# Splitting each recursive-product matmul into two half-width column pieces in the two-level Strassen-style kernel

A Trainium2 kernel in Tile, reviewed for correctness before it was run.

## The reference

~~~python
import numpy as np
import jax
import jax.numpy as jnp
def _softmax(x, axis=-1):
    return jax.nn.softmax(x, axis=axis)
def _gelu(x):
    return jax.nn.gelu(x, approximate=True)
def _silu(x):
    return jax.nn.silu(x)
def _sigmoid(x):
    return jax.nn.sigmoid(x)
def _layernorm(x, axis=-1, eps=1e-5):
    m = jnp.mean(x, axis=axis, keepdims=True)
    v = jnp.var(x, axis=axis, keepdims=True)
    return (x - m) / jnp.sqrt(v + eps)
def _scatter_add(tgt, idx, src, axis=0):
    return tgt.at[idx].add(src)
def _segment_sum(src, seg, n):
    return jax.ops.segment_sum(src, seg, n)
kernel_name = 'mk_rec_standalone_d1_rec_572006'
def setup_inputs(seed: int = 0):
    np.random.seed(seed)
    _w = jnp.asarray
    def _rec_inputs():
        import jax
        import jax.numpy as jnp
        _rk = jax.random.key(seed)
        r_x = -0.000520686 + 1.00062 * jax.random.normal(jax.random.fold_in(_rk, 1), (1024, 512), jnp.float32)
        return r_x
    r_x = _rec_inputs()
    def _L0_rec_setup():
        import jax, jax.numpy as jnp
        import numpy as np
        FEATURE_SIZE = 512
        MODEL_SIZE = 512
        EMBEDDING_SIZE = 64
        BATCH = 4096
        key = jax.random.key(seed)
        k_x, k_w, k_lw, k_lb = jax.random.split(key, 4)
        x = jax.random.normal(k_x, (BATCH, FEATURE_SIZE), dtype=jnp.float32)
        weight = jax.random.uniform(k_w, (EMBEDDING_SIZE, FEATURE_SIZE, MODEL_SIZE), dtype=jnp.float32)
        bound = 1.0 / np.sqrt(FEATURE_SIZE)
        lin_w = jax.random.uniform(k_lw, (MODEL_SIZE, FEATURE_SIZE), dtype=jnp.float32, minval=-bound, maxval=bound)
        lin_b = jax.random.uniform(k_lb, (MODEL_SIZE,), dtype=jnp.float32, minval=-bound, maxval=bound)
        return {'x': x, 'weight': weight, 'lin_w': lin_w, 'lin_b': lin_b}
    _L0_rec_all = _L0_rec_setup()
    _L0_rec_in = {k: v for k, v in _L0_rec_all.items() if k in ('weight', 'lin_w', 'lin_b', )}
    del _L0_rec_all
    return {
        "r_x": r_x,
        "L0_rec_weight": _L0_rec_in["weight"],
        "L0_rec_lin_w": _L0_rec_in["lin_w"],
        "L0_rec_lin_b": _L0_rec_in["lin_b"],
    }
def reference(r_x, L0_rec_weight, L0_rec_lin_w, L0_rec_lin_b):
    import jax
    import jax.numpy as jnp
    def _L0_rec_ref(x, weight, lin_w, lin_b):
        import jax, jax.numpy as jnp
        import numpy as np
        FEATURE_SIZE = 512
        MODEL_SIZE = 512
        EMBEDDING_SIZE = 64
        BATCH = 4096
        out_lin = x @ lin_w.T + lin_b
        xv = jnp.einsum('bf,efm->bem', x, weight)
        zp = jnp.einsum('bf,efm->bem', jnp.square(x), jnp.square(weight))
        interaction = 0.5 * jnp.sum(jnp.square(xv) - zp, axis=1)
        return out_lin + interaction
    y = _L0_rec_ref(r_x, L0_rec_weight, L0_rec_lin_w, L0_rec_lin_b)
    return y
~~~

## The kernel before

This version passed the check below.

~~~python
import heapq
from collections import defaultdict
from contextlib import ExitStack
from types import SimpleNamespace
import concourse.bass as bass
import concourse.tile as tile
from concourse import mybir
from concourse.bass import ts
from concourse._compat import with_exitstack
F32 = mybir.dt.float32
AF = mybir.ActivationFunctionType
ALU = mybir.AluOpType
AX = mybir.AxisListType
P = 128
G = 2
ORDER = (1, 6, 2, 7, 4, 5, 3)
SLOT = {1: 0, 7: 1, 2: 2, 4: 3, 5: 4, 6: 5, 3: 6}
PLACE = {5: -6, 3: -2, 1: 0, 6: 3, 2: 4, 7: 6, 4: 9}
PE, DVE, ACT, POOL, SP = "PE", "DVE", "ACT", "POOL", "SP"
class Plan:
    HOP = 0.18
    def __init__(self):
        self.ops = []
        self.writer = {}
        self.readers = defaultdict(list)
    def add(self, costs, emit, reads=(), writes=(), key=None, land=0.0, both=False):
        op = SimpleNamespace(
            n=len(self.ops), costs=costs, emit=emit, key=key, land=land,
            deps=set(), succ=[], latest=None, end=None, both=both,
        )
        for r in reads:
            if r in self.writer:
                op.deps.add(self.writer[r])
        for w in writes:
            op.deps.update(self.readers[w])
            if w in self.writer:
                op.deps.add(self.writer[w])
        for r in reads:
            self.readers[r].append(op.n)
        for w in writes:
            self.writer[w], self.readers[w] = op.n, []
        op.deps.discard(op.n)
        self.ops.append(op)
    def order(self, spare=4.0):
        ops = self.ops
        chain = sorted((o for o in ops if o.key is not None), key=lambda o: o.key)
        t = 0.0
        for o in chain:
            o.latest = t
            t += o.costs[PE]
        for o in reversed(ops):
            for d in o.deps:
                ops[d].succ.append(o.n)
        waiting = [len(o.succ) for o in ops]
        stack = [o for o in ops if not o.succ]
        while stack:
            o = stack.pop()
            latest = t if o.latest is None else o.latest
            cost = min(o.costs.values()) + o.land + self.HOP
            for x in o.succ:
                latest = min(latest, ops[x].latest - cost)
            o.latest = latest
            for d in o.deps:
                waiting[d] -= 1
                if not waiting[d]:
                    stack.append(ops[d])
        left = [len(o.deps) for o in ops]
        pending = {e: set() for e in (PE, ACT, DVE, POOL, SP)}
        free = dict.fromkeys(pending, 0.0)
        running = dict.fromkeys(pending)
        times = [self.HOP]
        done, late, nxt = [], 0.0, 0
        def release(o):
            for e in o.costs:
                pending[e].add(o.n)
        def ready(o):
            return max([0.0] + [ops[d].end for d in o.deps]) + self.HOP
        def longer(e, by):
            free[e] += by
            running[e].end += by
            heapq.heappush(times, free[e])
            heapq.heappush(times, running[e].end + self.HOP)
        for o in ops:
            if not left[o.n]:
                release(o)
        def pick(e, now):
            if e == PE:
                if nxt < len(chain):
                    o = chain[nxt]
                    if not left[o.n] and ready(o) <= now + 1e-6:
                        return o
                return None
            at = {n: ready(ops[n]) for n in pending[e]}
            for n in sorted((n for n in at if at[n] <= now + 1e-6),
                            key=lambda n: (ops[n].latest, n)):
                o = ops[n]
                if len(o.costs) > 1 and e == DVE and o.latest + late - now > spare:
                    continue
                until = now + o.costs[e]
                if not any(
                    now + 1e-6 < at[u] < until - 0.2
                    and ops[u].latest < o.latest
                    and ops[u].latest + late < until + 0.1
                    for u in at
                ):
                    return o
            return None
        while len(done) < len(ops):
            now = heapq.heappop(times)
            moved = True
            while moved:
                moved = False
                for e in pending:
                    if free[e] > now + 1e-6:
                        continue
                    o = pick(e, now)
                    if o is None:
                        continue
                    moved = True
                    if e == PE:
                        nxt += 1
                        late = max(late, now - o.latest)
                    cost = o.costs[e]
                    if e == DVE and o.both and free[POOL] > now + 0.1:
                        over = free[POOL] - now
                        cost += 0.9 * over
                        longer(POOL, 0.35 * over)
                    elif e == POOL and free[DVE] > now + 0.1 and running[DVE].both:
                        over = free[DVE] - now
                        cost += 0.5 * over
                        longer(DVE, 0.9 * over)
                    free[e] = now + cost
                    running[e] = o
                    o.end = free[e] + o.land
                    heapq.heappush(times, free[e])
                    heapq.heappush(times, o.end + self.HOP)
                    for f in o.costs:
                        pending[f].discard(o.n)
                    done.append((o, e))
                    for x in o.succ:
                        left[x] -= 1
                        if not left[x]:
                            release(ops[x])
        return done
@with_exitstack
def kernel_body(
    ctx: ExitStack,
    tc: tile.TileContext,
    xT: bass.AP,
    weight: bass.AP,
    lin_wT: bass.AP,
    lin_b: bass.AP,
    out: bass.AP,
):
    nc = tc.nc
    NG, NQ, _, NCB, KH, N = weight.shape
    B = xT.shape[1]
    M = out.shape[1]
    NB = B // P
    NK = 2 * KH
    MG = M // NG
    MI = MG // 4
    E = N // MI
    H = B // 2
    Q = B // 4
    sb = ctx.enter_context(tc.tile_pool(name="sb", bufs=1))
    dram = ctx.enter_context(
        tc.tile_pool(name="dram", bufs=1, space=bass.MemoryType.DRAM)
    )
    ps = ctx.enter_context(
        tc.tile_pool(name="ps", bufs=1, space=bass.MemoryType.PSUM)
    )
    ctx.enter_context(tc.manual_schedule())
    buf = {}
    def make(name, shape, pool=sb):
        buf[name] = pool.tile(shape, F32, tag=name, name=name)
        return name
    def ring(tag, n, shape, pool=sb):
        names = [make(f"{tag}_{i}", shape, pool) for i in range(n)]
        state = [0]
        def take():
            state[0] += 1
            return names[(state[0] - 1) % n]
        return take
    half = [P, 2, N]
    for i in range(1, 8):
        make(f"X{i}", [P, 7, Q])
    for q in ("w11", "w12", "w21", "w22a", "w22b", "T1", "T2"):
        for c in range(NCB):
            make(f"{q}.{c}", half)
    for pos in range(4):
        make(f"oa{pos}", half)
        make(f"ob{pos}", half)
    t_ring = {k: ring(f"t{k}", 2, [P, N]) for k in range(1, 5)}
    p5_ring, p53_ring = ring("p5", 2, half), ring("p53", 3, half)
    c_ring, wsq_ring = ring("c", 3, half), ring("wsq", 2, half)
    make("b1", [P, G, N], ps)
    make("b3", [P, G, N], ps)
    b2_ring = ring("b2", 2, [P, G, N], ps)
    acc_ring = ring("acc", 2, [P, NB, MG])
    w2_sum = sb.tile([P, NK, M], F32, tag="w2_sum", name="w2_sum")
    bias = sb.tile([P, M], F32, tag="bias", name="bias_sb")
    acc_dram = dram.tile([P, NB, M], F32, tag="accd", name="accd")
    lin_dram = dram.tile([P, NB, M], F32, tag="lind", name="lind")
    plan = Plan()
    engines = {DVE: nc.vector, POOL: nc.gpsimd}
    PAIR = 1.72
    def two_input(o, a, b, sub, size=1024, psum=False):
        costs = {DVE: 0.08 + 1.06 * size / 1024}
        if not psum:
            costs[POOL] = 0.14 + 2.19 * size / 1024
        def emit(e):
            f = engines[e].tensor_sub if sub else engines[e].tensor_add
            f(o, a, b)
        return costs, emit
    def whole(o, a, b, sub=False, only=None, psum=False):
        costs, emit = two_input(buf[o], buf[a], buf[b], sub, psum=psum)
        plan.add({e: c for e, c in costs.items() if only in (None, e)}, emit, (a, b), (o,),
                 both=not psum)
    def act(o, i, func, reads, writes, cost=1.04):
        def emit(_):
            if func is None:
                nc.scalar.copy(o, i)
            else:
                nc.scalar.activation(o, i, func)
        plan.add({ACT: cost}, emit, reads, writes)
    def reduce(o, i, reads, writes):
        plan.add(
            {DVE: 1.14},
            lambda _: nc.vector.tensor_reduce(
                o, i.rearrange("p a (m e) -> p a m e", e=E), axis=AX.X, op=ALU.add
            ),
            reads, writes,
        )
    def dma(o, i, reads, writes, cost=2.4, land=1.5, queue=nc.sync):
        plan.add({SP: cost}, lambda _: queue.dma_start(o, i), reads, writes, land=land)
    x_src = xT.rearrange("(p k) b -> p k b", k=NK)
    lw_src = lin_wT.rearrange("(p k) m -> p k m", k=NK)
    nc.gpsimd.dma_start(bias, lin_b.partition_broadcast(P))
    for k in range(NK):
        q, r = divmod(k, KH)
        for h in range(2):
            name = f"oa{2 * h + q}"
            dma(buf[name][:, r, :], x_src[:, k, ts(h, H)], (), ((name, r),),
                1.2, 2.0, nc.sync if h == 0 else nc.scalar)
        dma(buf[f"ob{q}"][:, r, :], lw_src[:, k, :], (), ((f"ob{q}", r),), 1.2, 2.0)
    lin_banks = ["b1", "b3", "b2_0", "b2_1"]
    for k in range(NK):
        q, r = divmod(k, KH)
        for g, bank in enumerate(lin_banks):
            h = g // 2
            def emit(_, k=k, q=q, r=r, g=g, h=h, bank=bank):
                for j in range(G):
                    nc.tensor.matmul(
                        buf[bank][:, j, :],
                        buf[f"oa{2 * h + q}"][:, r, ts((g * G + j) % (NB // 2), P)],
                        buf[f"ob{q}"][:, r, :],
                        start=(k == 0),
                        stop=(k == NK - 1),
                    )
            plan.add({PE: PAIR}, emit, ((f"oa{2 * h + q}", r), (f"ob{q}", r)),
                     (bank,), key=-1000 + 4 * k + g)
    for g, bank in enumerate(lin_banks):
        o = ("ob2", "ob3", "c_0", "c_1")[g]
        for j in range(G):
            costs, emit = two_input(buf[o][:, j, :], buf[bank][:, j, :], bias, False, 512, True)
            plan.add(costs, emit, (bank,), ((o, j),))
        dma(lin_dram[:, ts(g, G), :], buf[o], ((o, 0), (o, 1)), (o,))
    def block4(i):
        return buf[f"X{i}"][:, 0:4, :].rearrange("p (k q) b -> p k (q b)", k=2)
    a_buf = {"A11": "oa0", "A12": "oa1", "A21": "oa2", "A22": "oa3"}
    def a_parts(*names):
        return tuple((a_buf[n], r) for n in names if n in a_buf for r in range(KH)) + tuple(
            n for n in names if n not in a_buf
        )
    def a_ap(n):
        return buf[a_buf[n]] if n in a_buf else block4(int(n[1]))
    for i, n in ((1, "A11"), (2, "A12"), (4, "A22")):
        act(block4(i), a_ap(n), None, a_parts(n), (f"X{i}",))
    for i, a, b, sub in ((5, "A21", "A22", 0), (6, "X5", "A11", 1), (7, "A11", "A21", 1), (3, "A12", "X6", 1)):
        costs, emit = two_input(block4(i), a_ap(a), a_ap(b), sub)
        plan.add(costs, emit, a_parts(a, b), (f"X{i}",), both=True)
    for i in ORDER:
        x = buf[f"X{i}"]
        a11, a21, a12, a22 = (x[:, s, :] for s in range(4))
        s1, s2, s4 = (x[:, s, :] for s in range(4, 7))
        for o, a, b, sub in ((s1, a21, a22, 0), (s2, s1, a11, 1), (s4, a12, s2, 1), (a21, a11, a21, 1)):
            costs, emit = two_input(o, a, b, sub, 256)
            plan.add(costs, emit, (f"X{i}",), (f"X{i}",), both=True)
    for n in a_buf.values():
        plan.add({SP: 0.0}, None, (), (n,) + tuple((n, r) for r in range(KH)))
    for n in ("ob0", "ob1", "ob2", "ob3", "c_0", "c_1"):
        plan.add({SP: 0.0}, None, (), (n, (n, 0), (n, 1)))
    QUAD = ("w11", "w12", "w21", "w22")
    def w(g, q):
        return q + "ab"[g % 2] if q == "w22" else q
    def load(g):
        for q in (0, 1, 3, 2):
            for c in range(NCB):
                n = f"{w(g, QUAD[q])}.{c}"
                dma(buf[n], weight[g, q][:, c], (), (n,))
    def outer_sum(g, which):
        o, a, b = {
            1: ("T1", "w12", "w11"),
            2: ("T2", w(g, "w22"), "T1"),
            3: ("w12", w(g, "w22"), "w12"),
            4: ("w21", "w21", "T2"),
        }[which]
        for c in range(NCB):
            whole(f"{o}.{c}", f"{a}.{c}", f"{b}.{c}", True, DVE)
    def w_squares(g, q):
        row, col = divmod(QUAD.index(q), 2)
        for c in range(NCB):
            n, sq = f"{w(g, q)}.{c}", wsq_ring()
            act(buf[sq], buf[n], AF.Square, (n,), (sq,), 1.07)
            m = g * MG + (2 * col + c) * MI
            reduce(w2_sum[:, ts(row, KH), m:m + MI], buf[sq], (sq,), (("w2", row, m),))
    def finish(g, i, n, pos):
        row, col = {2: (0, 0), 3: (0, 1), 4: (1, 0), 5: (1, 1)}[i]
        q, cc = divmod(pos, 2)
        b, m = (row * 2 + q) * G, (col * 2 + cc) * MI
        act(buf[n], buf[n], AF.Square, (n,), (n,), 1.07)
        reduce(buf[acc_name[g]][:, b:b + G, m:m + MI], buf[n], (n,), ((acc_name[g], i, pos),))
    ADDEND = {6: "oa", 2: "oa", 7: "ob", 4: "oa", 3: "ob"}
    TARGET = {1: "oa", 6: "ob", 2: "oa", 7: "oa", 3: "ob"}
    RHS = {1: "w11", 2: "w21", 3: "w22", 4: "w21", 5: "T1", 6: "T2", 7: "w12"}
    acc_name = {}
    acc_parts = [(i, pos) for i in (2, 3, 4, 5) for pos in range(4)]
    def tree(s, g, i):
        r = [f"{w(g, RHS[i])}.{c}" for c in range(NCB)]
        b11, b21, b12, b22 = (buf[r[c]][:, k, :] for c in range(NCB) for k in range(KH))
        t = {k: t_ring[k]() for k in range(1, 5)}
        for k, a, b, reads in (
            (1, b12, b11, (r[0], r[1])),
            (2, b22, buf[t[1]], (r[1], t[1])),
            (3, b22, b12, (r[1],)),
            (4, b21, buf[t[2]], (r[0], t[2])),
        ):
            costs, emit = two_input(buf[t[k]], a, b, True, 512)
            plan.add({POOL: costs[POOL]}, emit, reads, (t[k],))
        rhs = {
            1: (b11, r[0]), 2: (b21, r[0]), 3: (b22, r[1]), 4: (buf[t[4]], t[4]),
            5: (buf[t[1]], t[1]), 6: (buf[t[2]], t[2]), 7: (buf[t[3]], t[3]),
        }
        def product(p, b, first):
            op, name = rhs[p]
            def emit(_):
                for j in range(G):
                    nc.tensor.matmul(
                        buf[b][:, j, :], buf[f"X{i}"][:, SLOT[p], ts(j, P)], op,
                        start=first, stop=True, skip_group_check=True,
                    )
            plan.add({PE: PAIR}, emit, (name, f"X{i}", b), (b,), key=7 * s + PLACE[p])
        def copy(o, b):
            act(buf[o], buf[b], None, (b,), (o,))
        def target(pos):
            return f"{TARGET[i]}{pos}" if i in TARGET else c_ring()
        def outer_psum(b, pos):
            if i == 1:
                copy(f"oa{pos}", b)
            elif i == 5:
                for n in (f"oa{pos}", f"ob{pos}"):
                    whole(n, n, b, psum=True)
                finish(g, i, f"oa{pos}", pos)
            else:
                o = target(pos)
                whole(o, b, f"{ADDEND[i]}{pos}", psum=True)
                if i in (2, 4, 3):
                    finish(g, i, o, pos)
        def outer_sbuf(b, p, pos):
            if i == 1:
                whole(f"oa{pos}", b, p, psum=True)
            elif i == 5:
                whole(p, b, p, psum=True)
                for n in (f"oa{pos}", f"ob{pos}"):
                    whole(n, n, p)
                finish(g, i, f"oa{pos}", pos)
            else:
                a, o = f"{ADDEND[i]}{pos}", target(pos)
                z = p if o == a else o
                whole(z, b, p, psum=True)
                whole(o, z, a)
                if i in (2, 4, 3):
                    finish(g, i, o, pos)
        b2, p5, p53 = b2_ring(), p5_ring(), p53_ring()
        product(5, "b3", True)
        copy(p5, "b3")
        product(3, "b3", False)
        copy(p53, "b3")
        product(1, "b1", True)
        copy(b2, "b1")
        product(6, b2, False)
        outer_sbuf(b2, p53, 1)
        product(2, "b1", False)
        outer_psum("b1", 0)
        product(7, b2, False)
        outer_sbuf(b2, p5, 3)
        product(4, b2, False)
        outer_psum(b2, 2)
    for g in range(NG):
        acc_name[g] = acc_ring()
        load(g)
        outer_sum(g, 1)
        outer_sum(g, 2)
        w_squares(g, "w12")
        for idx, i in enumerate(ORDER):
            if i == 1:
                w_squares(g, "w11")
            if i == 2:
                w_squares(g, "w21")
            if i == 7:
                outer_sum(g, 3)
            if i == 4:
                outer_sum(g, 4)
            if i == 5:
                w_squares(g, "w22")
            tree(7 * g + idx, g, i)
        if g + 1 < NG:
            names = tuple((acc_name[g], *k) for k in acc_parts)
            dma(acc_dram[:, :, ts(g, MG)], buf[acc_name[g]], names, names + (("accd", g),))
    xe = {(h, q): (f"w11.{q}", f"w12.{q}")[h] for h in range(2) for q in range(2)}
    last = acc_name[NG - 1]
    edge = M - MG
    acc_all = ("T2.0", "T2.1", w(NG, "w22") + ".0", w(NG, "w22") + ".1")
    lin_all = ("w21.0", "w21.1", "T1.0", "T1.1")
    for (h, q), n in xe.items():
        dma(buf[n], x_src[:, ts(q, KH), ts(h, H)], (), (n,))
    for g in range(NB // G):
        n, a = lin_all[g], acc_all[g]
        dma(buf[a][:, :, 0:edge], acc_dram[:, ts(g, G), 0:edge],
            tuple(("accd", x) for x in range(NG - 1)), (a,))
        dma(buf[n], lin_dram[:, ts(g, G), :], (), (n,))
    for n in xe.values():
        plan.add(
            {DVE: 1.24},
            lambda _, x=buf[n]: nc.vector.scalar_tensor_tensor(
                x, x, -0.5, x, ALU.mult, ALU.mult
            ),
            (n,), (n,),
        )
    def add_acc(g, lo, hi, a, reads):
        l = buf[lin_all[g]][:, :, lo:hi]
        plan.add(
            {DVE: 0.15 + 1.09 * (hi - lo) / N},
            lambda _: nc.vector.scalar_tensor_tensor(l, a, 0.5, l, ALU.mult, ALU.add),
            reads + (lin_all[g],), (lin_all[g],),
        )
    for g in range(NB // G):
        add_acc(g, 0, edge, buf[acc_all[g]][:, :, 0:edge], (acc_all[g],))
    for g in range(NB // G):
        rows = {0: (2, 3), 1: (4, 5)}[g // 2]
        reads = tuple((last, i, 2 * (g % 2) + c) for i in rows for c in range(2))
        add_acc(g, edge, M, buf[last][:, ts(g, G), :], reads)
    out_dst = out.rearrange("(n p) m -> p n m", p=P)
    w2_parts = tuple(("w2", row, m * MI) for row in range(2) for m in range(M // MI))
    for g, bank in enumerate(("b3", "b1", "b2_0", "b2_1")):
        o = acc_all[g]
        h = g // 2
        for j in range(G):
            def emit(_, bank=bank, g=g, h=h, j=j):
                for k in range(NK):
                    nc.tensor.matmul(
                        buf[bank][:, j, :],
                        buf[xe[h, k // KH]][:, k % KH, ts((g * G + j) % (NB // 2), P)],
                        w2_sum[:, k, :],
                        start=(k == 0), stop=(k == NK - 1),
                    )
            plan.add({PE: 2 * PAIR}, emit, (xe[h, 0], xe[h, 1]) + w2_parts,
                     ((bank, j),) + ((bank,) if j == 0 else ()), key=1e6 + 2 * g + j)
            costs, emit = two_input(
                buf[o][:, j, :], buf[bank][:, j, :], buf[lin_all[g]][:, j, :], False, 512, True
            )
            plan.add(costs, emit, ((bank, j), lin_all[g], o), ((o, "out", j),))
            dma(out_dst[:, g * G + j, :], buf[o][:, j, :], ((o, "out", j),), ())
    for op, engine in plan.order():
        if op.emit:
            op.emit(engine)
def kernel(r_x, L0_rec_weight, L0_rec_lin_w, L0_rec_lin_b):
    import numpy as np
    import concourse.bacc as bacc
    from concourse.bass_utils import run_bass_kernel_spmd
    w = np.asarray(L0_rec_weight)
    n_e, n_f, n_m = w.shape
    p, n_k, width = 128, n_f // 128, 512
    m_in = width // n_e
    groups = n_m // (4 * m_in)
    w = w.reshape(n_e, p, 2, n_k // 2, groups, 2, 2, m_in).transpose(4, 2, 5, 1, 6, 3, 7, 0)
    arrays = {
        "xT": np.ascontiguousarray(np.asarray(r_x).T),
        "weight": np.ascontiguousarray(w).reshape(groups, 4, p, 2, n_k // 2, width),
        "lin_wT": np.ascontiguousarray(np.asarray(L0_rec_lin_w).T),
        "lin_b": np.ascontiguousarray(L0_rec_lin_b),
    }
    nc = bacc.Bacc("TRN2", target_bir_lowering=False, num_devices=1)
    args = [
        nc.dram_tensor(n, a.shape, F32, kind="ExternalInput").ap()
        for n, a in arrays.items()
    ]
    shape = (arrays["xT"].shape[1], arrays["lin_wT"].shape[1])
    args.append(nc.dram_tensor("out", shape, F32, kind="ExternalOutput").ap())
    with tile.TileContext(nc) as tc:
        kernel_body(tc, *args)
    r = run_bass_kernel_spmd(nc, [arrays], core_ids=[0])
    return r.results[0]["out"]
~~~

## The change

The change narrows the moving operand of every matmul in `product` from 512 columns to two passes of 256, using the same stationary block `buf[f"X{i}"][:, SLOT[p], ts(j, P)]` for both halves. Each half writes its own columns of the same PSUM bank, and the two together cover what the single matmul covered. The accumulation flags, the plan's dependencies and the PE order are kept, so the rest of the schedule is untouched.

~~~diff
--- before.py
+++ after.py
@@ -345,12 +345,15 @@
         def product(p, b, first):
             op, name = rhs[p]
             def emit(_):
                 for j in range(G):
-                    nc.tensor.matmul(
-                        buf[b][:, j, :], buf[f"X{i}"][:, SLOT[p], ts(j, P)], op,
-                        start=first, stop=True, skip_group_check=True,
-                    )
+                    for h in range(2):
+                        nc.tensor.matmul(
+                            buf[b][:, j, ts(h, N // 2)],
+                            buf[f"X{i}"][:, SLOT[p], ts(j, P)],
+                            op[:, ts(h, N // 2)],
+                            start=first, stop=True, skip_group_check=True,
+                        )
             plan.add({PE: PAIR}, emit, (name, f"X{i}", b), (b,), key=7 * s + PLACE[p])
         def copy(o, b):
             act(buf[o], buf[b], None, (b,), (o,))
         def target(pos):
~~~

## The check

The check is the build for the chip, then a run in the instruction-level simulator with its race detector on. The run must end, and the outputs must be finite and agree with the reference within bounds. The ways it can end:

A. it passes
B. a data race: two accesses to the same memory (SBUF, PSUM or DRAM) that nothing orders, a PSUM bank conflict among them
C. a semaphore race: a wait that different increments can meet, or an increment or clear that is not ordered with a wait and can change what the wait sees
D. deadlock or hang: instructions wait on each other for ever, whether the build finds the cycle, the simulator stops, or the run times out
E. NaN or inf turns up in an output or on the way
F. wrong values: finite, but they differ from the reference by more than the check allows
G. a read of memory that was never written or still holds another tile's data, or an access out of bounds
H. the build refuses the kernel: no space, an operand or instruction that the hardware rules do not allow, or a check of the builder such as low-precision accumulation
I. the chip stops the program with an error

## The review, before the run

**PSUM written-bits (highest risk).** A slice `buf[b][:, j, :]` is 512 fp32 values, exactly one 2 KiB bank. Both halves of a product therefore share one bank and the same four quadrants, and both carry `start=first`. The Trainium skill's PSUM page states that a start matmul clears the written-bits of the whole 2 KiB bank on the quadrants it writes, not just the bits of its own columns. Only the bits are cleared; the data stays.

Trace of `product(5, "b3", True)` for one j:
- h=0, start: the bank's bits are cleared, columns 0–255 are written, and their bits are set.
- h=1, start: the bank's bits are cleared again, including those of columns 0–255. Columns 256–511 are written and their bits set.
- `copy(p5, "b3")` reads correct data in all 512 columns, since clearing leaves data alone. ScalarE does not touch the bits.

Then `product(3, "b3", False)`:
- h=0, no start: the bits of columns 0–255 are clear, so P3 overwrites P5.
- h=1, no start: the bits are set, so P3 adds to P5.

`p53` therefore holds P3 alone in its left half and P5+P3 in its right half. The same happens on b1: `product(1, "b1", True)` followed by `product(2, "b1", False)` leaves P2 instead of P1+P2 in columns 0–255. The old single 512-column matmul set every bit of the bank after its one clear, so it had no such hole. `skip_group_check=True` turns off the group check for these matmuls, so a refusal by that check is unlikely.

**Reach of the error.** `outer_psum("b1", 0)` takes position 0 and `outer_sbuf(b2, p53, 1)` takes position 1, in all 7 trees of all 16 groups. Both positions have q=0 in `divmod(pos, 2)`, hence row blocks 0, 1, 4 and 5. With N=512, E=64 and MI=8, columns 0–255 are the first 4 of each 8 output features. About 512 × 256 of the 1024 × 512 outputs lose a whole product before squaring. Weights lie in [0,1) and the contraction is 512 long, so xv has a spread near 13 and the sum of 64 squares is near 11000. A missing sub-product is far beyond rounding. All values stay finite.

**b2 ring.** It is seeded by `copy(b2, "b1")` and only accumulated with `first=False`. Its bits come from the full-width linear phase, `start=(k == 0)` on b2_0 and b2_1. No later start touches these banks until the final phase, so every bit stays set and the halves add correctly. The seed is read before P2 is issued and is right. Safe.

**Banks.** b1, b3, b2_0 and b2_1 take 2 banks each, 8 in total. The two halves never cross a bank. Safe.

**Order between engines.** Tile tracks `buf[b]`. The copies read all columns and so wait for both halves; the next writer waits for the copy. The plan keeps the (b,) read and write and the PE keys: b3 sees P5 at 7s−6, P3 at 7s−2 and the next P5 at 7s+1; b1 sees P1 at 7s, P2 at 7s+4 and the next P1 at 7s+7. No bank is restarted early. Safe against races.

**Deadlock and slots.** No tile, ring or dependency is added, and emission order is unchanged. Only the matmul count doubles. `PAIR` is just a cost estimate. Safe.

**Shapes.** `op` is a 2-D [P, 512] view in all seven `rhs` entries (`b11`, `buf[t[k]]` and so on), so `op[:, ts(h, N // 2)]` is [P, 256] and matches the output slice. fp32 throughout. Safe.

**Uninitialised reads.** Both halves are written before any copy. Safe.

**Final phase.** `start=(k == 0)` at full width on each bank is unchanged. Safe.

**Least trust:** `start=first` on the h=1 matmul into the bank that h=0 has just opened. Passing `start=first and h == 0` would keep the bits: h=1 would find clear bits and overwrite, and the later products would add.

Chances: A 6%, B 1%, C 1%, D 1%, E 1%, F 86%, G 2%, H 2%, I 0%.

Forecast: F

## The result

The version gave wrong values.

~~~text
output 0 (1024, 512): relative error 3.704e-01 (under 2e-2 is asked for); farthest at (0, 369): -4601.98291015625 for 23601.841796875
~~~

## Why

The fault is in `product`: both half-width matmuls of a pass carry `start=first`. `buf[b][:, j, :]` is 512 fp32 values, one 2 KiB PSUM bank, so `ts(h, N // 2)` puts the two halves in one bank and the same quadrants. The Trainium skill's PSUM page says that a start matmul clears the written-bits of the whole bank on those quadrants, without touching data. A matmul without start adds where the bit is set and overwrites where it is clear.

Order of events on b1, for each j:
- `product(1, "b1", True)`, h=0: bits cleared, columns 0–255 written, their bits set.
- h=1: all bits cleared again, columns 256–511 written, their bits set.
- `copy(b2, "b1")` reads correct data everywhere.
- `product(2, "b1", False)`, h=0: bits clear, so P2 overwrites P1. h=1: bits set, so P2 is added.

On b3, P3 overwrites P5 in the left half in the same way, and `p53` loses P5 there.

The reported point fits. Column 369 is 11·32 + 16 + 0·8 + 1, that is group 11, outer column 1, inner column block 0, feature 1 of 8. With E = 64, feature 1 lies in columns 64–127 of the bank, in the damaged left half. Row 0 is in the first row block. The pair is position 0, which `outer_psum("b1", 0)` takes from b1.

The value can fit as well. P1 is `a11` times `b11` and P2 is `a12` times `b21`, so losing P1 leaves half of the 512-long contraction at position 0. The `zp` term, computed apart, is intact: half its sum over 64 embeddings is about 0.5·64·512/3 ≈ 5461. The output 23601.8 needs a sum of squares near 58000. The output −4601.98 needs only about 1700, ignoring the linear part. If the x values of the remaining 256 features nearly cancel in that row, the variance of the uniform weights alone gives 64·256/12 ≈ 1365. That cancellation is an assumption, as the inputs are not printed. The result is finite and wrong, and nothing is unwritten, so no NaN arises.

Nothing orders these events wrongly: the plan's `(b,)` dependencies, the keys and the copies are as before. The b2 banks are seeded by ScalarE and get only `first=False` products. Their bits come from the full-width linear phase, so they accumulate correctly.

No repair is shown. The smallest one the evidence supports is `start=first and h == 0` in the new call (not run). The h=0 matmul then clears the bank once. The h=1 matmul finds its columns' bits clear, overwrites them and sets them, and leaves the left half's bits set. P3 and P2 then add in both halves. This cures the cause. Going back to one 512-column matmul also cures it, as the version before shows by passing. `skip_group_check=True` was already in the version before; it does not make the values wrong.

Not settled: the message gives one relative error and one point, with no map of the wrong elements and no definition of the norm. So the predicted split by column half and row block is checked against that one point only. The loss at position 1 through `p53` rests on the code alone.

## On a chip

Yes, by the PSUM page of the Trainium skill, which describes this as measured on trn2: a second start in the same bank and quadrant clears the first group's bits, and the next matmul without start overwrites its partial sum with no error raised. The chip would silently return the same kind of wrong sums; no chip run is shown.

## The review in hindsight

The review was right in both letter and cause. The deciding step was to size `buf[b][:, j, :]` as exactly one bank and then follow the written-bits through two starts: "the bank's bits are cleared again, including those of columns 0–255." It then looked at the next matmul without start instead of stopping at the copy, which still reads correct data.

It also separated the b2 ring, where no start happens, from b1 and b3. Its predicted damage, the first 4 of each 8 features in row blocks 0, 1, 4 and 5, contains the reported point (0, 369).

One step could have gone further: it called the loss "far beyond rounding" from a spread of 13, without noting that losing P1 at position 0 halves the contraction. That would have predicted damaged outputs at position 0 whose sum of squares comes from 256 features against an intact `zp` term.

## What to carry to other kernels

When a matmul is split by output columns, check whether the pieces share a PSUM bank and quadrant. If they do, and an earlier piece is still to be added to, a start flag on a later piece loses the earlier piece's partial sum, because start clears the written-bits of the whole bank on the quadrants it writes and not just its own columns. A read straight after the split still looks right; follow the bits to the next matmul without start, which is where a partial sum is overwritten.
